# A change to a kernel

A Trainium2 kernel in raw Bass. Each change is traced through the code before it is run; then its result is given, and at the end why.

## The inputs

From the reference program:

~~~python
kernel_name = 'mk_gnn_resnorm_d1_gnn_r32_f15448'
_drawn_inputs = setup_inputs
def setup_inputs(seed: int=0):
    np.random.seed(seed)
    _w = jnp.asarray
    def _rec_inputs():
        import jax
        import jax.numpy as jnp
        _gk = jax.random.key(seed)
        x = -0.0001126 + 1 * jax.random.normal(jax.random.fold_in(_gk, 1), (3125, 256), jnp.float32)
        src = jax.random.randint(jax.random.fold_in(_gk, 2), (50000,), 0, 3125, jnp.int32)
        dst = jax.random.randint(jax.random.fold_in(_gk, 3), (50000,), 0, 3125, jnp.int32)
        _o = jnp.argsort(dst, stable=True)
        src = src[_o]
        dst = dst[_o]
        edge_type_8 = jax.random.randint(jax.random.fold_in(_gk, 12), (50000,), 0, 8, jnp.int32)
        return (x, src, dst, edge_type_8)
    x, src, dst, edge_type_8 = _rec_inputs()
    def _L0_gnn_setup():
        import jax, jax.numpy as jnp
        import numpy as np
        N, E, R, H, D = (30000, 9375, 8, 8, 32)
        IN_F = 256
        NEG_SLOPE = 0.2
        key = jax.random.key(seed)
        k = jax.random.split(key, 6)
        x = jax.random.normal(k[0], (N, IN_F), dtype=jnp.float32)
        W = jax.random.normal(k[1], (R, H * D, IN_F), dtype=jnp.float32) * 0.05
        attn_src = jax.random.normal(k[2], (H, D), dtype=jnp.float32) * 0.1
        attn_dst = jax.random.normal(k[3], (H, D), dtype=jnp.float32) * 0.1
        edge_index = jax.random.randint(k[4], (2, E), 0, N, dtype=jnp.int64) if jax.config.read('jax_enable_x64') else jax.random.randint(k[4], (2, E), 0, N, dtype=jnp.int32)
        edge_type = jax.random.randint(k[5], (E,), 0, R, dtype=edge_index.dtype)
        return dict(x=x, W=W, attn_src=attn_src, attn_dst=attn_dst, edge_index=edge_index, edge_type=edge_type)
    _L0_gnn_all = _L0_gnn_setup()
    _L0_gnn_in = {k: v for k, v in _L0_gnn_all.items() if k in ('W', 'attn_src', 'attn_dst')}
    del _L0_gnn_all
    return {'x': x, 'src': src, 'dst': dst, 'edge_type_8': edge_type_8, 'L0_gnn_W': _L0_gnn_in['W'], 'L0_gnn_attn_src': _L0_gnn_in['attn_src'], 'L0_gnn_attn_dst': _L0_gnn_in['attn_dst']}
def setup_inputs(seed=0):
    import zlib
    import numpy as np
    out = dict(_drawn_inputs(seed))
    spreads = {}
    factors = {}
    for name, (base, spread) in spreads.items():
        noise = np.random.default_rng([zlib.crc32(name.encode()), seed]).standard_normal(out[name].shape)
        drawn = base * np.exp(spread * noise) if base else spread * noise
        out[name] = jnp.asarray(drawn.astype(out[name].dtype))
    for name, factor in factors.items():
        out[name] = (out[name] * factor).astype(out[name].dtype)
    return out
~~~

## The kernel

This version passes the check below. Parts that the changes do not touch are left out, as marked.

~~~python
import numpy as np
N, F = 3125, 256
R, H, D = 8, 8, 32
E = 50000
NEG_SLOPE = 0.2
DENOM_EPS = 1e-12
LN_EPS = 1e-5
P = 128
KT = F // P
WINDOWS = -(-N // P)
TAIL = N - (WINDOWS - 1) * P
EP = 125
T = 4
GE = EP * T
GROUPS = E // GE
STEPS = GROUPS - 1 + WINDOWS
Q = 4
QUADS = STEPS // Q
SLOTS = 3
ROW = F + H
HD = D + 1
GROW = ROW + H
C = 4
PRE = 5
PAD = 32
BIG = 1e30
assert GROUPS * GE == E and QUADS * Q == STEPS and PRE * WINDOWS == STEPS + 1
assert (QUADS - 1) % SLOTS == 0 and WINDOWS % (2 * C) == 1
def gnn_kernel(nc, x, src, dst, etype, W, attn_src, attn_dst, out):
    import concourse.bass as bass
    from concourse import mybir
    from contextlib import ExitStack
    ALU = mybir.AluOpType
    ACT = mybir.ActivationFunctionType
    F32 = mybir.dt.float32
    F32R = mybir.dt.float32r
    I32 = mybir.dt.int32
    AXX = mybir.AxisListType.X
    ds = bass.ds
    with ExitStack() as ctx:
        def sb(name, shape, dt=F32, c=ctx):
            return c.enter_context(nc.sbuf_tensor(name, shape, dt))
        def ps(name):
            return ctx.enter_context(nc.psum_tensor(name, [P, 512], F32))
        def sem(name):
            return ctx.enter_context(nc.semaphore(name))
        def dram(name, shape, dt=F32):
            return nc.dram_tensor(name, shape, dt, kind="Internal").ap()
        table = dram("table", [N * R, ROW])
        rec_d = dram("rec_d", [GROUPS, EP, T * 4], I32)
        brk_d = dram("brk_d", [GROUPS, 2 * GE])
        dstrow_d = dram("dstrow_d", [GROUPS, GE])
        xT_d = dram("xT_d", [WINDOWS, P, 2 * KT * P])
        sdst_d = dram("sdst_d", [WINDOWS, P, 2 * H * R])
        ident = sb("ident", [P, P])
        iota_row = sb("iota_row", [P, P], I32)
        iota_col = sb("iota_col", [P, 1], I32)
        pcol = sb("pcol", [P, 1])
        cnt = sb("cnt", [P, STEPS])
        win = sb("win", [P, STEPS])
        win128 = sb("win128", [P, STEPS])
        node = sb("node", [P, STEPS])
        keep = sb("keep", [P, STEPS])
        gtab = sb("gtab", [1, STEPS], I32)
        wtab = sb("wtab", [1, STEPS], I32)
        rec = sb("rec", [EP, STEPS, T, 4], I32)
        sdS = sb("sdS", [EP, STEPS, T, H])
        eps = sb("eps", [P, 1])
        build = ExitStack()
        ones = sb("ones", [P, P], c=build)
        headsel = sb("headsel", [P, 2, H], c=build)
        attn_col = sb("attn_col", [P, 2, 2], c=build)
        Bd = sb("Bd", [P, 2, 2 * H], c=build)
        Wnat = sb("Wnat", [P, 2 * R, F], c=build)
        WT = [sb(f"WT{l}", [P, KT, R * F], F32R, build) for l in "hl"]
        A = [sb(f"A{l}", [P, KT, 2 * H * R], F32R, build) for l in "hl"]
        dstE = sb("dstE", [GROUPS, GE], I32, build)
        srcE = sb("srcE", [GROUPS, GE], I32, build)
        typE = sb("typE", [GROUPS, GE], I32, build)
        recE = sb("recE", [GROUPS, GE, 4], I32, build)
        neE = sb("neE", [GROUPS, GE], c=build)
        brkE = sb("brkE", [GROUPS, 2, GE], c=build)
        dstF = sb("dstF", [GROUPS, GE], c=build)
        wlast = sb("wlast", [GROUPS, 1], I32, build)
        glast = sb("glast", [GROUPS, 1], c=build)
        cmp = sb("cmp", [GROUPS, STEPS], c=build)
        xin = sb("xin", [P, 2, C, F], c=build)
        xTs = sb("xTs", [P, 2, C, 2, KT * P], F32R, build)
        sdo = sb("sdo", [P, 2, C, 2, H * R], F32R, build)
        ssrc = sb("ssrc", [P, WINDOWS, R * H], c=build)
        xT = sb("xT", [P, 2, 2, KT, P], F32R, build)
        hbuf = sb("hbuf", [P, 2, R, H, HD], c=build)
        drow = sb("drow", [P, PRE, GE], c=build)
        sdw = sb("sdw", [P, PRE, 2, H * R], F32R, build)
        ohT = sb("ohT", [P, 2, GE], F32R, build)
        rmask = sb("rmask", [EP, 2, T, R], c=build)
        sdm = sb("sdm", [EP, 2, T * H, R], c=build)
        build.close()
        G = sb("G", [EP, SLOTS, Q * T, GROW])
        idx = sb("idx", [EP, SLOTS, Q * T], I32)
        sraw = sb("sraw", [EP, T * Q, H])
        s4 = sb("s4", [EP, T, Q, PAD])
        sT = sb("sT", [P, GE])
        fwd = sb("fwd", [P, GE])
        mT = sb("mT", [P, GE])
        brk = sb("brk", [P, 2, 2, GE])
        dif = sb("dif", [EP, T * Q, H])
        onehot = sb("onehot", [EP, 2, T, P])
        M = sb("M", [P, 2, H])
        dab = sb("dab", [P, 2, 2 * H])
        eab = sb("eab", [P, 2, 2 * H])
        accS = sb("accS", [P, 2, ROW])
        tsum = sb("tsum", [P, 2, ROW])
        accW = sb("accW", [P, WINDOWS, H, HD])
        xres = sb("xres", [P, WINDOWS, F])
        rden = sb("rden", [P, PRE, H])
        st = sb("st", [P, PRE, 6])
        mv = sb("mv", [P, PRE, 2])
        rstd = sb("rstd", [P, PRE])
        psX = [ps(f"psX{b}") for b in range(2)]
        psH = [ps(f"psH{b}") for b in range(4)]
        psE = [ps(f"psE{b}") for b in range(2)]
        psT, psM = psX
        psP = psH
        edges_in, w_in, attn_in = sem("edges_in"), sem("w_in"), sem("attn_in")
        consts0, consts = sem("consts0"), sem("consts")
        prep, rec_out, tabs = sem("prep"), sem("rec_out"), sem("tabs")
        ne_made, last_made, cols_made = sem("ne_made"), sem("last_made"), sem("cols_made")
        cmp_made, win_made, keep_made, cnt_mm = sem("cmp_made"), sem("win_made"), sem("keep_made"), sem("cnt_mm")
        bd_made, a_mm, a_hi, a_lo = sem("bd_made"), sem("a_mm"), sem("a_hi"), sem("a_lo")
        wt_mm, wt_hi, wt_lo = sem("wt_mm"), sem("wt_hi"), sem("wt_lo")
        x_in = [sem(f"x_in{b}") for b in range(2)]
        xt_mm, xt_hi, xt_lo = sem("xt_mm"), sem("xt_hi"), sem("xt_lo")
        sc_mm, ssrc_out, sd_hi, sd_lo = sem("sc_mm"), sem("ssrc_out"), sem("sd_hi"), sem("sd_lo")
        chunk_st = [sem(f"chunk_st{b}") for b in range(2)]
        xT_in = [sem(f"xT_in{b}") for b in range(2)]
        h_mm, h_out, hs_out = sem("h_mm"), sem("h_out"), sem("hs_out")
        h_st = [sem(f"h_st{b}") for b in range(2)]
        drow_in = [sem(f"drow_in{b}") for b in range(PRE)]
        sdw_in = [sem(f"sdw_in{b}") for b in range(PRE)]
        rec_in = [sem(f"rec_in{b}") for b in range(PRE)]
        oht, rm_made, sd_mm, sdm_made, sd_done = sem("oht"), sem("rm_made"), sem("sd_mm"), sem("sdm_made"), sem("sd_done")
        idx_made = sem("idx_made")
        gath = [[sem(f"gath{z}_{g}") for g in range(Q)] for z in range(SLOTS)]
        zeroed, xres_in = sem("zeroed"), sem("xres_in")
        sraw_made, s4_made = sem("sraw_made"), sem("s4_made")
        sT_mm, sT_out = sem("sT_mm"), sem("sT_out")
        brk_in = [sem(f"brk_in{b}") for b in range(2)]
        fwd_made, mT_made, m_mm = sem("fwd_made"), sem("mT_made"), sem("m_mm")
        dif_made, w_made, first_made = sem("dif_made"), sem("w_made"), sem("first_made")
        oh_made, msg_made, p_mm = sem("oh_made"), sem("msg_made"), sem("p_mm")
        mnew, dab_made, eab_made = sem("mnew"), sem("dab_made"), sem("eab_made")
        acc_scaled = sem("acc_scaled")
        scaled, acc_made, acc_st = sem("scaled"), sem("acc_made"), sem("acc_st")
        rd_made, y_made, ysum_made, stats_made = sem("rd_made"), sem("y_made"), sem("ysum_made"), sem("stats_made")
        mv_made, root_made, rstd_made, o_made, o_st = sem("mv_made"), sem("root_made"), sem("rstd_made"), sem("o_made"), sem("o_st")
        block = ctx.enter_context(nc.Block())
        TABS = 5
        SWEEPS = (WINDOWS - 1) // 2
        CHUNKS = (WINDOWS - 1) // C
        @block.sync
        def _(sp):
            sp.dma_start(dstE[:, :], dst.rearrange("(g e) -> g e", g=GROUPS)).then_inc(edges_in, 16)
            for r in range(R):
                sp.dma_start(Wnat[:, 2 * r:2 * r + 2, :], W[r].rearrange("(a o) f -> o a f", a=2)).then_inc(w_in, 16)
            sp.dma_start(srcE[:, :], src.rearrange("(g e) -> g e", g=GROUPS)).then_inc(edges_in, 16)
            sp.dma_start(typE[:, :], etype.rearrange("(g e) -> g e", g=GROUPS)).then_inc(edges_in, 16)
            sp.wait_ge(prep, 7)
            sp.dma_start(rec_d.rearrange("g p c -> g (p c)"), recE[:, :, :].rearrange("g e c -> g (e c)")).then_inc(rec_out, 16)
            sp.dma_start(brk_d, brkE[:, :, :].rearrange("g a e -> g (a e)")).then_inc(rec_out, 16)
            sp.dma_start(dstrow_d, dstF[:, :]).then_inc(rec_out, 16)
            sp.wait_ge(rec_out, 48)
            sp.wait_ge(tabs, TABS)
            def stage(s, j, cond):
                g = sp.value_load(gtab[0:1, ds(s, 1)], min_val=0, max_val=GROUPS - 1)
                if cond is not None:
                    sp.wait_ge(oht, cond)
                sp.dma_start(drow[:, j, :], dstrow_d[ds(g, 1), :].to_broadcast([P, GE])).then_inc(drow_in[j], 16)
                sp.dma_start(rec[:, ds(s, 1), :, :].rearrange("p a t c -> p (a t c)"),
                             rec_d[ds(g, 1), :, :].rearrange("a p c -> p (a c)")).then_inc(rec_in[j], 16)
            for j in range(PRE):
                stage(j, j, None)
            with sp.Fori(1, WINDOWS - 1) as i:
                for j in range(PRE):
                    stage(i * PRE + j, j, i * PRE + j + 1 - PRE)
            for j in range(PRE - 1):
                s = (WINDOWS - 1) * PRE + j
                stage(s, j, s + 1 - PRE)
            def breaks(q, b):
                for g_ in range(Q):
                    g = sp.value_load(gtab[0:1, ds(q * Q + g_, 1)], min_val=0, max_val=GROUPS - 1)
                    sp.dma_start(brk[g_ * PAD:g_ * PAD + H, b, :, :].rearrange("p a e -> p (a e)"),
                                 brk_d[ds(g, 1), :].to_broadcast([H, 2 * GE])).then_inc(brk_in[b], 16)
            def keep_acc(s, b):
                w = sp.value_load(wtab[0:1, ds(s, 1)], min_val=0, max_val=WINDOWS - 1)
                sp.wait_ge(acc_made, s + 3)
                sp.wait_ge(acc_st, s * 16 + 32)
                sp.dma_start(accW[:, ds(w, 1), :, :].rearrange("p a h d -> p (a h d)"), accS[:, b, :]).then_inc(acc_st, 16)
            sp.wait_ge(zeroed, 3)
            sp.wait_ge(acc_made, 2)
            breaks(0, 0)
            breaks(1, 1)
            for b in range(2):
                sp.dma_start(accW[:, b, :, :].rearrange("p h d -> p (h d)"), accS[:, b, :]).then_inc(acc_st, 16)
                sp.wait_ge(acc_st, 16 * (b + 1))
            sp.dma_start(xres[:, 0:WINDOWS - 1, :], x[0:(WINDOWS - 1) * P, :].rearrange("(w p) f -> p w f", p=P)).then_inc(xres_in, 16)
            sp.dma_start(xres[0:TAIL, WINDOWS - 1, :], x[(WINDOWS - 1) * P:N, :]).then_inc(xres_in, 16)
            for g_ in range(Q):
                keep_acc(g_, g_ % 2)
            with sp.Fori(0, (QUADS - 3) // 2) as i:
                for b in range(2):
                    q = i * 2 + b + 2
                    sp.wait_ge(mT_made, q - 1)
                    breaks(q, b)
                    for g_ in range(Q):
                        keep_acc((q - 1) * Q + g_, g_ % 2)
            sp.wait_ge(mT_made, QUADS - 2)
            breaks(QUADS - 1, (QUADS - 1) % 2)
            for s in range((QUADS - 2) * Q, STEPS):
                keep_acc(s, s % 2)
            for c in range(WINDOWS // PRE):
                sp.wait_ge(o_made, PRE * (c + 1))
                whole = PRE if c + 1 < WINDOWS // PRE else PRE - 1
                sp.dma_start(out[c * PRE * P:(c * PRE + whole) * P, :].rearrange("(w p) f -> p w f", p=P),
                             xres[:, c * PRE:c * PRE + whole, :]).then_inc(o_st, 16)
            sp.dma_start(out[(WINDOWS - 1) * P:N, :], xres[0:TAIL, WINDOWS - 1, :]).then_inc(o_st, 16)
            sp.wait_ge(o_st, 16 * (WINDOWS // PRE + 1))
        @block.gpsimd
        def _(pool):
            nc.gpsimd.memset(ident[:, :], 0.0).then_inc(consts0, 1)
            nc.gpsimd.memset(headsel[:, :, :], 1.0).then_inc(consts0, 1)
            nc.gpsimd.iota(iota_row[:, :], pattern=[[1, P]], base=0, channel_multiplier=0).then_inc(consts, 1)
            nc.gpsimd.iota(iota_col[:, :], pattern=[[1, 1]], base=0, channel_multiplier=1).then_inc(consts, 1)
            nc.gpsimd.memset(ones[:, :], 1.0).then_inc(consts, 1)
            pool.wait_ge(consts0, 2)
            nc.gpsimd.affine_select(out=ident[:, :], in_=ident[:, :], compare_op=ALU.not_equal, fill=1.0,
                                    base=0, pattern=[[-1, P]], channel_multiplier=1).then_inc(consts, 1)
            nc.gpsimd.affine_select(out=headsel[:, :, :], in_=headsel[:, :, :], compare_op=ALU.is_ge, fill=0.0,
                                    base=0, pattern=[[P, 2], [-D, H]], channel_multiplier=1).then_inc(consts0, 1)
            pool.wait_ge(consts0, 3)
            nc.gpsimd.affine_select(out=headsel[:, :, :], in_=headsel[:, :, :], compare_op=ALU.is_ge, fill=0.0,
                                    base=D - 1, pattern=[[-P, 2], [D, H]], channel_multiplier=-1).then_inc(consts, 1)
            def stage_scores(s, j, cond):
                w = pool.value_load(wtab[0:1, ds(s, 1)], min_val=0, max_val=WINDOWS - 1)
                if cond is not None:
                    pool.wait_ge(sd_mm, cond)
                pool.dma_start(sdw[:, j, :, :].rearrange("p a c -> p (a c)").bitcast(F32),
                               sdst_d[ds(w, 1), :, :].rearrange("a p c -> p (a c)")).then_inc(sdw_in[j], 16)
            pool.wait_ge(tabs, TABS)
            for b, n in ((0, CHUNKS // 2 + 1), (1, CHUNKS // 2)):
                pool.wait_ge(chunk_st[b], 32 * n)
            for j in range(PRE):
                stage_scores(j, j, None)
            with pool.Fori(1, WINDOWS - 1) as i:
                for j in range(PRE):
                    stage_scores(i * PRE + j, j, i * PRE + j + 1 - PRE)
            for j in range(PRE - 1):
                s = (WINDOWS - 1) * PRE + j
                stage_scores(s, j, s + 1 - PRE)
            for j, n in ((0, WINDOWS), (1, WINDOWS), (2, WINDOWS), (3, WINDOWS), (4, WINDOWS - 1)):
                pool.wait_ge(rec_in[j], 16 * n)
            for b, n in ((0, SWEEPS + 1), (1, SWEEPS)):
                pool.wait_ge(h_st[b], 16 * n)
            pool.wait_ge(sd_done, STEPS)
            def gather(q, z, cond, n=None):
                if n is not None:
                    for g in range(Q):
                        pool.wait_ge(gath[z][g], n)
                nc.gpsimd.tensor_copy(idx[:, z, :].rearrange("p (g t) -> p g t", g=Q),
                                      rec[:, ds(q * Q, Q), :, 0]).then_inc(idx_made, 1)
                pool.wait_ge(idx_made, q + 1)
                pool.nop(nofuse=True)
                for g in range(Q):
                    if cond is not None:
                        pool.wait_ge(p_mm, cond + g)
                        pool.nop(nofuse=True)
                    for t in range(T):
                        nc.gpsimd.indirect_dma_start(G[:, z, g * T + t, 0:ROW], None, table,
                                                     bass.IndirectOffsetOnAxis(ap=idx[:, z, g * T + t:g * T + t + 1], axis=0)).then_inc(gath[z][g], 16)
            for z in range(SLOTS):
                gather(z, z, None)
            with pool.Fori(1, QUADS // SLOTS) as i:
                for z in range(SLOTS):
                    gather(i * SLOTS + z, z, (i * SLOTS + z - SLOTS) * Q + 1, i * 16 * T)
            gather(QUADS - 1, 0, (QUADS - 1 - SLOTS) * Q + 1, (QUADS // SLOTS) * 16 * T)
            pool.wait_ge(xres_in, 32)
            for c in range(WINDOWS // PRE):
                pool.wait_ge(y_made, c + 1)
                cs = slice(c * PRE, (c + 1) * PRE)
                nc.gpsimd.tensor_tensor(xres[:, cs, :].rearrange("p w (h d) -> p (w h) d", h=H), accW[:, cs, :, 0:D].rearrange("p w h d -> p (w h) d"),
                                        xres[:, cs, :].rearrange("p w (h d) -> p (w h) d", h=H), ALU.add).then_inc(ysum_made, 1)
        @block.tensor
        def _(pe):
            HI_LO = ((0, 0), (0, 1), (1, 0))
            pe.wait_ge(consts, 5)
            pe.wait_ge(cmp_made, 1)
            nc.tensor.matmul(psE[0][:, 0:STEPS], ones[0:GROUPS, :], cmp[:, :], start=True, stop=True).then_inc(cnt_mm, 1)
            pe.wait_ge(w_in, 16 * R)
            for c in range(2 * R):
                if c >= 2:
                    pe.wait_ge(wt_lo, c - 1)
                for k in range(KT):
                    mm = nc.tensor.transpose(psX[c % 2][:, k * P:(k + 1) * P], Wnat[:, c, k * P:(k + 1) * P], ident[:, :])
# ... lines 304 to 313 left out
            def turn_x(n, b, cb, j):
                if not (isinstance(n, int) and n < 2):
                    pe.wait_ge(sd_lo, n - 1)
                    pe.wait_ge(ssrc_out, n - 1)
                for k in range(KT):
                    mm = nc.tensor.transpose(psX[b][:, k * P:(k + 1) * P], xin[:, cb, j, k * P:(k + 1) * P], ident[:, :])
                mm.then_inc(xt_mm, 1)
            def score(n, b, cb, j):
                pe.wait_ge(xt_lo, n + 1)
                for k in range(KT):
                    for m, (xp, ap) in enumerate(HI_LO):
                        mm = nc.tensor.matmul(psX[b][:, 256:384], xTs[:, cb, j, xp, k * P:(k + 1) * P], A[ap][:, k, :],
                                              start=k + m == 0, stop=k == KT - 1 and m == 2)
                mm.then_inc(sc_mm, 1)
            def chunk(c, cb, landed, tiles=C):
                pe.wait_ge(x_in[cb], landed)
                for j in range(tiles):
                    turn_x(c * C + j, j % 2, cb, j)
                    if j:
                        score(c * C + j - 1, (j - 1) % 2, cb, j - 1)
                score(c * C + tiles - 1, (tiles - 1) % 2, cb, tiles - 1)
            chunk(0, 0, 16)
            chunk(1, 1, 16)
            with pe.Fori(1, CHUNKS // 2) as i:
                for cb in range(2):
                    chunk(i * 2 + cb, cb, i * 16 + 16)
            chunk(CHUNKS, 0, 16 * (CHUNKS // 2 + 1), 1)
            def sd_step(s, j, b, c, n):
                pe.wait_ge(sdw_in[j], n)
                pe.wait_ge(oht, s + 1)
                if c is not None:
                    pe.wait_ge(sdm_made, c)
                for t in range(T):
                    for m in range(2):
                        mm = nc.tensor.matmul(psE[b][0:EP, t * 64:t * 64 + 64],
                                              ohT[:, b, :].rearrange("p (e t) -> p t e", t=T)[:, t, :],
                                              sdw[:, j, m, :], start=m == 0, stop=m == 1)
                mm.then_inc(sd_mm, 1)
            def table_tile(i, b, landed, steps, hcond, first):
                pe.wait_ge(xT_in[b], landed)
                done = 0
                for c in range(4):
                    if hcond is not None:
                        pe.wait_ge(h_out, hcond + c)
                    for k in range(KT):
# ... lines 359 to 366 left out
            table_tile(1, 1, 16, PRE, 1, False)
            with pe.Fori(1, SWEEPS) as i:
                for b in range(2):
                    table_tile(i * 2 + b, b, i * 16 + 16, PRE, (i * 2 + b - 1) * 4 + 1, False)
            n = WINDOWS - 1
            table_tile(n, 0, 16 * (SWEEPS + 1), PRE - 1, (n - 1) * 4 + 1, False)
            def sums(q, g, z):
                s = q * Q + g
                pe.wait_ge(oh_made, s + 1)
                pe.wait_ge(msg_made, s + 1)
                pe.wait_ge(first_made, q + 1)
                if not (isinstance(q, int) and q == 0):
                    pe.wait_ge(scaled, s - 3)
                for t in range(T):
                    mm = nc.tensor.matmul(psP[g][:, 0:GROW], onehot[:, g % 2, t, :], G[:, z, g * T + t, :],
                                          start=t == 0, stop=t == T - 1)
                mm.then_inc(p_mm, 1)
            def turn_scores(q):
                pe.wait_ge(s4_made, q + 1)
                if not (isinstance(q, int) and q == 0):
                    pe.wait_ge(sT_out, q)
                for t in range(T):
                    mm = nc.tensor.transpose(psT[:, t * P:t * P + EP], s4[:, t, :, :].rearrange("p g h -> p (g h)"), ident[0:EP, 0:EP])
                mm.then_inc(sT_mm, 1)
            def turn_max(q):
                pe.wait_ge(mT_made, q + 1)
                if not (isinstance(q, int) and q == 0):
                    pe.wait_ge(first_made, q)
                for t in range(T):
                    mm = nc.tensor.transpose(psM[0:EP, t * P:(t + 1) * P], mT[:, :].rearrange("p (e t) -> p t e", t=T)[:, t, :], ident[:, :])
                mm.then_inc(m_mm, 1)
            def quad(q, z):
                sums(q - 1, 0, z)
                turn_scores(q)
                sums(q - 1, 1, z)
                turn_max(q)
                sums(q - 1, 2, z)
                sums(q - 1, 3, z)
# ... lines 405 to 407 left out
            for q in range(1, SLOTS + 1):
                quad(q, q - 1)
            with pe.Fori(1, (QUADS - 1) // SLOTS) as i:
                for z in range(SLOTS):
                    quad(i * SLOTS + z + 1, z)
            for g in range(Q):
                sums(QUADS - 1, g, (QUADS - 1) % SLOTS)
        @block.scalar
        def _(act):
            def load_chunk(c, cb):
                act.dma_start(xin[:, cb, :, :], x[ds(c * C * P, C * P), :].rearrange("(j p) f -> p j f", p=P)).then_inc(x_in[cb], 16)
            for a, v in enumerate((attn_src, attn_dst)):
                act.dma_start(attn_col[:, a, :], v.rearrange("h d -> (h d)").rearrange("(a o) -> o a", a=2), allow_slow_non_contiguous=True).then_inc(attn_in, 16)
# ... lines 421 to 430 left out
            def keep_xT(n, b, cb, j):
                act.wait_ge(xt_mm, n + 1)
                nc.scalar.copy(xTs[:, cb, j, 0, :], psX[b][:, 0:256]).then_inc(xt_hi, 1)
            def keep_scores(n, b, cb, j):
                act.wait_ge(sc_mm, n + 1)
                nc.scalar.copy(sdo[:, cb, j, 0, :], psX[b][:, 320:384]).then_inc(sd_hi, 1)
                nc.scalar.copy(ssrc[:, ds(n, 1), :].rearrange("p a c -> p (a c)"), psX[b][:, 256:320]).then_inc(ssrc_out, 1)
            def store_chunk(c, cb, tiles=C):
                if tiles == C:
                    act.wait_ge(xt_lo, c * C + C)
                    act.dma_start(xT_d[ds(c * C, C), :, :].rearrange("j p c -> p j c"),
                                  xTs[:, cb, :, :, :].rearrange("p j a c -> p j (a c)").bitcast(F32)).then_inc(chunk_st[cb], 16)
                    act.wait_ge(sd_lo, c * C + C)
                    act.dma_start(sdst_d[ds(c * C, C), :, :].rearrange("j p c -> p j c"),
                                  sdo[:, cb, :, :, :].rearrange("p j a c -> p j (a c)").bitcast(F32)).then_inc(chunk_st[cb], 16)
                else:
# ... lines 447 to 450 left out
            def keep_chunk(c, cb, stored, load, tiles=C):
                if stored is not None:
                    act.wait_ge(chunk_st[cb], stored)
                for j in range(tiles):
                    keep_xT(c * C + j, j % 2, cb, j)
                    if j:
                        keep_scores(c * C + j - 1, (j - 1) % 2, cb, j - 1)
                if load is not None:
                    load()
                keep_scores(c * C + tiles - 1, (tiles - 1) % 2, cb, tiles - 1)
                store_chunk(c, cb, tiles)
            keep_chunk(0, 0, None, lambda: load_chunk(2, 0))
            keep_chunk(1, 1, None, lambda: load_chunk(3, 1))
            with act.Fori(1, CHUNKS // 2 - 1) as i:
                for cb in range(2):
                    keep_chunk(i * 2 + cb, cb, i * 32, lambda: load_chunk(i * 2 + cb + 2, cb))
# ... lines 467 to 470 left out
            def load_xT(n, b):
                act.dma_start(xT[:, b, :, :, :].rearrange("p a k n -> p (a k n)").bitcast(F32), xT_d[ds(n, 1), :, :].rearrange("a p c -> p (a c)")).then_inc(xT_in[b], 16)
            def keep_tile(i, b, stored, load, rows=P):
                if stored is not None:
                    act.wait_ge(h_st[b], stored)
                nc.scalar.copy(hbuf[:, b, :, :, D], ssrc[:, ds(i, 1), :].rearrange("p a (r h) -> p (a r) h", r=R)).then_inc(hs_out, 1)
                for c in range(4):
                    act.wait_ge(h_mm, i * 4 + c + 1)
                    nc.scalar.copy(hbuf[:, b, 2 * c:2 * c + 2, :, 0:D].rearrange("p r h d -> p (r h) d"),
                                   psH[c][:, :].rearrange("p (r d) -> p r d", d=D)).then_inc(h_out, 1)
                if load is not None:
                    load_xT(i + 2, b)
                act.wait_ge(h_out, i * 4 + 4)
                act.wait_ge(hs_out, i + 1)
                act.dma_start(table[ds(i * P * R, rows * R), :].rearrange("(p r) c -> p (r c)", r=R),
                              hbuf[0:rows, b, :, :, :].rearrange("p r h d -> p (r h d)")).then_inc(h_st[b], 16)
            for b, n in ((0, CHUNKS // 2 + 1), (1, CHUNKS // 2)):
# ... lines 488 to 491 left out
            for b in range(2):
                keep_tile(b, b, None, True)
            with act.Fori(1, SWEEPS - 1) as i:
                for b in range(2):
                    keep_tile(i * 2 + b, b, i * 16, True)
# ... lines 497 to 500 left out
            for b, n in ((0, SWEEPS + 1), (1, SWEEPS)):
                act.wait_ge(h_st[b], 16 * n)
            act.wait_ge(sd_done, STEPS)
            def keep_sT(q):
                act.wait_ge(sT_mm, q + 1)
                if not (isinstance(q, int) and q == 0):
                    act.wait_ge(fwd_made, q)
                nc.scalar.activation(sT[:, :].rearrange("p (e t) -> p e t", t=T),
                                     psT[:, :].rearrange("p (t e) -> p e t", t=T)[:, 0:EP, :], ACT.Relu).then_inc(sT_out, 1)
            def weights(q, z):
                act.wait_ge(dif_made, q + 1)
                gw = G[:, z, :, 0:ROW].rearrange("p (g t) (h d) -> p g t h d", g=Q, h=H)
                for g in range(Q):
                    i_ = nc.scalar.activation(gw[:, g, :, :, D],
                                              dif[:, :, :].rearrange("p (t g) h -> p g t h", g=Q)[:, g, :, :], ACT.Exp)
                i_.then_inc(w_made, 1)
            def shifts(q, g):
                s = q * Q + g
                b = g % 2
                act.wait_ge(dab_made, s * 2 + 4)
                act.wait_ge(acc_made, s + 1)
                nc.scalar.activation(eab[:, b, :], dab[:, b, :], ACT.Exp).then_inc(eab_made, 1)
                act.wait_ge(eab_made, s + 1)
                for h in range(H):
                    i_ = nc.scalar.activation(tsum[:, b, h * HD:(h + 1) * HD], psP[g][:, h * HD:(h + 1) * HD], ACT.Copy, scale=eab[:, b, H + h:H + h + 1])
                i_.then_inc(scaled, 1)
            def quad(q, z, before=True):
                if before:
                    shifts(q - 2, 3)
                keep_sT(q)
                shifts(q - 1, 0)
                shifts(q - 1, 1)
                weights(q, (z + 1) % SLOTS)
                shifts(q - 1, 2)
            keep_sT(0)
            weights(0, 0)
            for q in range(1, SLOTS + 1):
                quad(q, q - 1, q > 1)
            with act.Fori(1, (QUADS - 1) // SLOTS) as i:
                for z in range(SLOTS):
                    quad(i * SLOTS + z + 1, z)
            shifts(QUADS - 2, 3)
            for g in range(Q):
                shifts(QUADS - 1, g)
            for c in range(WINDOWS // PRE):
                act.wait_ge(mv_made, PRE * (c + 1))
# ... lines 547 to 552 left out
        def _(dve):
# ... lines 554 to 558 left out
            dve.wait_ge(edges_in, 48)
            v.tensor_scalar(wlast[:, :], dstE[:, GE - 1:GE], 7, None, ALU.arith_shift_right).then_inc(last_made, 1)
            v.tensor_tensor(neE[:, 1:GE], dstE[:, 1:GE], dstE[:, 0:GE - 1], ALU.not_equal).then_inc(ne_made, 1)
            dve.wait_ge(last_made, 1)
            v.tensor_tensor(glast[:, :], wlast[:, :], iota_col[0:GROUPS, :], ALU.add).then_inc(last_made, 1)
            v.memset(recE[:, 0:1, 3:4], 1).then_inc(prep, 1)
            v.memset(brkE[:, 0, 0:1], -BIG).then_inc(prep, 1)
            v.memset(brkE[:, 1, GE - 1:GE], -BIG).then_inc(prep, 1)
            dve.wait_ge(last_made, 2)
            v.tensor_scalar(cmp[:, :], iota_row[0:GROUPS, 0:STEPS], glast[:, 0:1], None, ALU.is_gt).then_inc(cmp_made, 1)
            v.scalar_tensor_tensor(out=recE[:, :, 0], in0=srcE[:, :], scalar=float(R), in1=typE[:, :], op0=ALU.mult, op1=ALU.add).then_inc(cols_made, 1)
            v.tensor_copy(recE[:, :, 1], dstE[:, :]).then_inc(cols_made, 1)
# ... lines 571 to 573 left out
            dve.wait_ge(ne_made, 1)
            v.tensor_copy(recE[:, 1:GE, 3], neE[:, 1:GE]).then_inc(prep, 1)
            v.tensor_scalar(brkE[:, 0, 1:GE], neE[:, 1:GE], -BIG, None, ALU.mult).then_inc(prep, 1)
            v.tensor_scalar(brkE[:, 1, 0:GE - 1], neE[:, 1:GE], -BIG, None, ALU.mult).then_inc(prep, 1)
            dve.wait_ge(attn_in, 32)
            for a in range(2):
                v.tensor_tensor(Bd[:, :, a * H:(a + 1) * H], headsel[:, :, :],
                                attn_col[:, a, :].unsqueeze(2).to_broadcast([P, 2, H]), ALU.mult).then_inc(bd_made, 1)
            dve.wait_ge(cnt_mm, 1)
            v.tensor_scalar(cnt[:, :], psE[0][:, 0:STEPS], float(GROUPS - 1), None, ALU.min).then_inc(tabs, 1)
            dve.wait_ge(tabs, 1)
            v.tensor_tensor(win[:, :], iota_row[:, 0:STEPS], cnt[:, :], ALU.subtract).then_inc(win_made, 1)
            v.tensor_copy(gtab[:, :], cnt[0:1, :]).then_inc(tabs, 1)
            dve.wait_ge(win_made, 2)
            v.tensor_copy(wtab[:, :], win[0:1, :]).then_inc(tabs, 1)
            v.tensor_scalar(node[:, :], win[:, :], float(P), pcol[:, 0:1], ALU.mult, ALU.add).then_inc(tabs, 1)
            v.tensor_scalar(win128[:, :], win[:, :], float(P), None, ALU.mult).then_inc(tabs, 1)
            v.tensor_tensor(keep[:, 1:STEPS], win[:, 1:STEPS], win[:, 0:STEPS - 1], ALU.is_equal).then_inc(keep_made, 1)
            for c in range(2 * R):
                dve.wait_ge(wt_hi, c + 1)
# ... lines 594 to 601 left out
            def low_xT(n, b, cb, j):
                dve.wait_ge(xt_hi, n + 1)
                v.tensor_tensor(xTs[:, cb, j, 1, :], psX[b][:, 0:256], xTs[:, cb, j, 0, :].bitcast(F32), ALU.subtract).then_inc(xt_lo, 1)
            def low_scores(n, b, cb, j):
                dve.wait_ge(ssrc_out, n + 1)
                v.tensor_tensor(sdo[:, cb, j, 1, :], psX[b][:, 320:384], sdo[:, cb, j, 0, :].bitcast(F32), ALU.subtract).then_inc(sd_lo, 1)
            def low_chunk(c, cb, stored, tiles=C):
                if stored is not None:
                    dve.wait_ge(chunk_st[cb], stored)
                for j in range(tiles):
                    low_xT(c * C + j, j % 2, cb, j)
                    if j:
                        low_scores(c * C + j - 1, (j - 1) % 2, cb, j - 1)
                low_scores(c * C + tiles - 1, (tiles - 1) % 2, cb, tiles - 1)
            low_chunk(0, 0, None)
            low_chunk(1, 1, None)
            with dve.Fori(1, CHUNKS // 2) as i:
                for cb in range(2):
                    low_chunk(i * 2 + cb, cb, i * 32)
            low_chunk(CHUNKS, 0, 32 * (CHUNKS // 2), 1)
            def oht_step(s, j, b, n, cond):
                dve.wait_ge(drow_in[j], n)
                dve.wait_ge(rec_in[j], n)
                if cond is not None:
                    dve.wait_ge(sd_mm, cond)
                v.tensor_scalar(ohT[:, b, :], drow[:, j, :], node[:, ds(s, 1)], None, ALU.is_equal).then_inc(oht, 1)
                v.tensor_tensor(rmask[:, b, :, :], rec[:, ds(s, 1), :, 2:3].rearrange("p a t c -> p (a t) c").to_broadcast([EP, T, R]),
                                iota_row[0:EP, 0:R].unsqueeze(1).to_broadcast([EP, T, R]), ALU.is_equal).then_inc(rm_made, 1)
            def pick_step(s, b):
                dve.wait_ge(sd_mm, s + 1)
                dve.wait_ge(rm_made, s + 1)
                v.tensor_tensor(sdm[:, b, :, :].rearrange("p (t h) r -> p t h r", t=T),
                                psE[b][0:EP, 0:256].rearrange("p (t h r) -> p t h r", t=T, h=H),
                                rmask[:, b, :, :].unsqueeze(2).to_broadcast([EP, T, H, R]), ALU.mult).then_inc(sdm_made, 1)
                dve.wait_ge(sdm_made, s + 1)
                v.tensor_reduce(sdS[:, ds(s, 1), :, :].rearrange("p a t h -> p (a t h)"), sdm[:, b, :, :],
                                axis=AXX, op=ALU.add).then_inc(sd_done, 1)
            oht_step(0, 0, 0, 16, None)
            oht_step(1, 1, 1, 16, None)
            pick_step(0, 0)
            with dve.Fori(0, SWEEPS) as i:
                for j in range(2 * PRE):
                    s = i * (2 * PRE) + j + 2
                    oht_step(s, (j + 2) % PRE, j % 2, (i * 2 + (j + 2) // PRE + 1) * 16, s - 1)
                    pick_step(s - 1, (j + 1) % 2)
            for s in (STEPS - 2, STEPS - 1):
                oht_step(s, s % PRE, s % 2, (s // PRE + 1) * 16, s - 1)
                pick_step(s - 1, (s - 1) % 2)
            pick_step(STEPS - 1, 1)
            dve.wait_ge(sd_done, STEPS)
            dve.wait_ge(keep_made, 3)
            for b, n in ((0, SWEEPS + 1), (1, SWEEPS)):
# ... lines 654 to 664 left out
            def scores(q, z, n):
                for g in range(Q):
                    dve.wait_ge(gath[z][g], n)
                gs = G[:, z, :, 0:ROW].rearrange("p (g t) (h d) -> p g t h d", g=Q, h=H)
                for g in range(Q):
                    i_ = v.tensor_tensor(sraw[:, :, :].rearrange("p (t g) h -> p g t h", g=Q)[:, g, :, :], gs[:, g, :, :, D],
                                         sdS[:, ds(q * Q + g, 1), :, :].rearrange("p a t h -> p (a t) h"), ALU.add)
                i_.then_inc(sraw_made, 1)
                dve.wait_ge(sraw_made, q + 1)
                v.scalar_tensor_tensor(out=s4[:, :, :, 0:H].rearrange("p t g h -> p (t g) h"), in0=sraw[:, :, :],
                                       scalar=NEG_SLOPE, in1=sraw[:, :, :], op0=ALU.mult, op1=ALU.max).then_inc(s4_made, 1)
            def scans(q, b, n):
                dve.wait_ge(sT_out, q + 1)
                dve.wait_ge(brk_in[b], n)
                v.tensor_tensor_scan(fwd[:, :], brk[:, b, 0, :], sT[:, :], -BIG, ALU.add, ALU.max).then_inc(fwd_made, 1)
                dve.wait_ge(fwd_made, q + 1)
                if not (isinstance(q, int) and q == 0):
                    dve.wait_ge(m_mm, q)
                v.tensor_tensor_scan(mT[:, ::-1], brk[:, b, 1, ::-1], fwd[:, ::-1], -BIG, ALU.add, ALU.max).then_inc(mT_made, 1)
            def shifted(q, z):
                dve.wait_ge(m_mm, q + 1)
                pm = psM[0:EP, :].rearrange("p (c h) -> p c h", h=PAD)[:, :, 0:H]
                if not (isinstance(q, int) and q == 0):
                    dve.wait_ge(w_made, q)
                v.tensor_tensor(dif[:, :, :], s4[:, :, :, 0:H].rearrange("p t g h -> p (t g) h"), pm, ALU.subtract).then_inc(dif_made, 1)
                v.tensor_tensor(G[:, z, :, ROW:GROW].rearrange("p (g t) h -> p g t h", g=Q),
                                pm.rearrange("p (t g) h -> p g t h", g=Q),
                                rec[:, ds(q * Q, Q), :, 3:4].to_broadcast([EP, Q, T, H]), ALU.mult).then_inc(first_made, 1)
            def messages(q, z, g):
                s = q * Q + g
                v.scalar_tensor_tensor(out=onehot[:, g % 2, :, :],
                                       in0=rec[:, ds(s, 1), :, 1:2].rearrange("p a t c -> p (a t) c").to_broadcast([EP, T, P]),
                                       scalar=win128[0:EP, ds(s, 1)],
                                       in1=iota_row[0:EP, :].unsqueeze(1).to_broadcast([EP, T, P]),
                                       op0=ALU.subtract, op1=ALU.is_equal).then_inc(oh_made, 1)
                dve.wait_ge(w_made, q + 1)
                f = G[:, z, g * T:(g + 1) * T, 0:ROW].rearrange("p t (h d) -> p t h d", h=H)
                v.tensor_tensor(f[:, :, :, 0:D], f[:, :, :, 0:D], f[:, :, :, D:HD].to_broadcast([EP, T, H, D]), ALU.mult).then_inc(msg_made, 1)
            def maxima(q, g):
                s = q * Q + g
                b, o_ = g % 2, (g + 1) % 2
                dve.wait_ge(p_mm, s + 1)
                dve.wait_ge(mnew, s + 1)
                dve.wait_ge(dab_made, s * 2 + 2)
                k = keep[:, ds(s, 1)]
                ms = psP[g][:, ROW:GROW]
                v.scalar_tensor_tensor(out=M[:, b, :], in0=M[:, o_, :], scalar=k, in1=ms, op0=ALU.mult, op1=ALU.max).then_inc(mnew, 1)
                dve.wait_ge(mnew, s + 2)
                v.scalar_tensor_tensor(out=dab[:, b, 0:H], in0=M[:, o_, :], scalar=k, in1=M[:, b, :], op0=ALU.mult, op1=ALU.subtract).then_inc(dab_made, 1)
                v.tensor_tensor(dab[:, b, H:2 * H], ms, M[:, b, :], ALU.subtract).then_inc(dab_made, 1)
            def merge(q, g):
                s = q * Q + g
                b = g % 2
                dve.wait_ge(scaled, s + 1)
                dve.wait_ge(acc_made, s + 2)
                dve.wait_ge(acc_st, s * 16 + 16)
                v.scalar_tensor_tensor(out=accS[:, b, :].rearrange("p (h d) -> p h d", h=H),
                                       in0=accS[:, (g + 1) % 2, :].rearrange("p (h d) -> p h d", h=H), scalar=keep[:, ds(s, 1)],
                                       in1=eab[:, b, 0:H].unsqueeze(2).to_broadcast([P, H, HD]), op0=ALU.mult, op1=ALU.mult).then_inc(acc_scaled, 1)
                dve.wait_ge(acc_scaled, s + 1)
                v.tensor_tensor(accS[:, b, :], accS[:, b, :], tsum[:, b, :], ALU.add).then_inc(acc_made, 1)
            scores(0, 0, 16 * T)
            scans(0, 0, 16 * Q)
            shifted(0, 0)
            def quad(q, c, gathered, broken, before=True):
                zq, zp = (c + 1) % SLOTS, c % SLOTS
                messages(q - 1, zp, 0)
                if before:
                    maxima(q - 2, 3)
                    merge(q - 2, 2)
                scores(q, zq, gathered)
                messages(q - 1, zp, 1)
                maxima(q - 1, 0)
                if before:
                    merge(q - 2, 3)
                scans(q, (c + 1) % 2, broken)
                messages(q - 1, zp, 2)
                maxima(q - 1, 1)
                merge(q - 1, 0)
                shifted(q, zq)
                messages(q - 1, zp, 3)
                maxima(q - 1, 2)
                merge(q - 1, 1)
            for q in range(1, 2 * SLOTS + 1):
                quad(q, q - 1, (q // SLOTS + 1) * 16 * T, (q // 2 + 1) * 16 * Q, q > 1)
            with dve.Fori(1, (QUADS - 1) // (2 * SLOTS)) as i:
                for c in range(2 * SLOTS):
                    quad(i * (2 * SLOTS) + c + 1, c, (i * 2 + (c + 1) // SLOTS + 1) * 16 * T, (i * SLOTS + (c + 1) // 2 + 1) * 16 * Q)
            zl = (QUADS - 1) % SLOTS
            messages(QUADS - 1, zl, 0)
            maxima(QUADS - 2, 3)
            merge(QUADS - 2, 2)
            for g in range(1, Q):
                messages(QUADS - 1, zl, g)
                maxima(QUADS - 1, g - 1)
                if g == 1:
                    merge(QUADS - 2, 3)
                else:
                    merge(QUADS - 1, g - 2)
            maxima(QUADS - 1, Q - 1)
            merge(QUADS - 1, Q - 2)
            merge(QUADS - 1, Q - 1)
            dve.wait_ge(acc_st, 16 * (STEPS + 2))
            def divide(c):
                cs = slice(c * PRE, (c + 1) * PRE)
                if c:
                    dve.wait_ge(y_made, c)
                v.tensor_scalar(rden[:, :, :], accW[:, cs, :, D], DENOM_EPS, None, ALU.add).then_inc(rd_made, 1)
                dve.wait_ge(rd_made, 2 * c + 1)
                v.reciprocal(rden[:, :, :], rden[:, :, :]).then_inc(rd_made, 1)
                dve.wait_ge(rd_made, 2 * c + 2)
                a = accW[:, cs, :, 0:D].rearrange("p w h d -> p (w h) d")
                v.tensor_tensor(a, a, rden[:, :, :].rearrange("p w h -> p (w h)").unsqueeze(2).to_broadcast([P, PRE * H, D]), ALU.mult).then_inc(y_made, 1)
            def statistics(c):
                dve.wait_ge(ysum_made, c + 1)
# ... lines 780 to 795 left out
def kernel(x, src, dst, edge_type_8, L0_gnn_W, L0_gnn_attn_src, L0_gnn_attn_dst):
    import concourse.bacc as bacc
    from concourse import mybir
    from concourse.bass_utils import run_bass_kernel_spmd
# ... lines 800 to 803 left out
    for name, a in named.items():
        a = np.ascontiguousarray(a)
        arrays[f"in_{name}"] = a
        aps[name] = nc.dram_tensor(f"in_{name}", a.shape, mybir.dt.from_np(a.dtype), kind="ExternalInput").ap()
    out = nc.dram_tensor("out_0", (N, F), mybir.dt.float32, kind="ExternalOutput").ap()
# ... lines 809 to 812 left out
~~~

## The check

Each version is built for the chip and then run in the instruction-level simulator with its race detector on. The run must end, and the outputs must be finite and agree with the reference within bounds. A version can fail by a data race, a semaphore race, a deadlock, NaN or inf, wrong values, a read of memory that it has not written, or a refusal by the build. The simulator fills memory that was never written with NaN and refuses most reads of bytes that still belong to an earlier tile.

## Change 1, to the kernel above

~~~diff
--- before.py
+++ after.py
@@ -49,6 +49,7 @@
         table = dram("table", [N * R, ROW])
         rec_d = dram("rec_d", [GROUPS, EP, T * 4], I32)
         brk_d = dram("brk_d", [GROUPS, 2 * GE])
+        brks_d = dram("brks_d", [STEPS, 2 * GE])
         dstrow_d = dram("dstrow_d", [GROUPS, GE])
         xT_d = dram("xT_d", [WINDOWS, P, 2 * KT * P])
         sdst_d = dram("sdst_d", [WINDOWS, P, 2 * H * R])
@@ -138,6 +139,7 @@
         h_st = [sem(f"h_st{b}") for b in range(2)]
         drow_in = [sem(f"drow_in{b}") for b in range(PRE)]
         sdw_in = [sem(f"sdw_in{b}") for b in range(PRE)]
+        brks_out = [sem(f"brks_out{b}") for b in range(PRE)]
         rec_in = [sem(f"rec_in{b}") for b in range(PRE)]
         oht, rm_made, sd_mm, sdm_made, sd_done = sem("oht"), sem("rm_made"), sem("sd_mm"), sem("sdm_made"), sem("sd_done")
         idx_made = sem("idx_made")
@@ -171,26 +173,30 @@
             sp.dma_start(dstrow_d, dstF[:, :]).then_inc(rec_out, 16)
             sp.wait_ge(rec_out, 48)
             sp.wait_ge(tabs, TABS)
-            def stage(s, j, cond):
+            def stage(s, j, cond, brk_n=None):
                 g = sp.value_load(gtab[0:1, ds(s, 1)], min_val=0, max_val=GROUPS - 1)
                 if cond is not None:
                     sp.wait_ge(oht, cond)
                 sp.dma_start(drow[:, j, :], dstrow_d[ds(g, 1), :].to_broadcast([P, GE])).then_inc(drow_in[j], 16)
                 sp.dma_start(rec[:, ds(s, 1), :, :].rearrange("p a t c -> p (a t c)"),
                              rec_d[ds(g, 1), :, :].rearrange("a p c -> p (a c)")).then_inc(rec_in[j], 16)
+                if cond is not None:
+                    sp.wait_ge(brks_out[j], brk_n)
+                sp.dma_start(brks_d[ds(s, 1), :], brk_d[ds(g, 1), :]).then_inc(brks_out[j], 16)
             for j in range(PRE):
                 stage(j, j, None)
             with sp.Fori(1, WINDOWS - 1) as i:
                 for j in range(PRE):
-                    stage(i * PRE + j, j, i * PRE + j + 1 - PRE)
+                    stage(i * PRE + j, j, i * PRE + j + 1 - PRE, i * 16)
             for j in range(PRE - 1):
                 s = (WINDOWS - 1) * PRE + j
-                stage(s, j, s + 1 - PRE)
+                stage(s, j, s + 1 - PRE, (WINDOWS - 1) * 16)
+            for j in range(PRE):
+                sp.wait_ge(brks_out[j], 16 * (WINDOWS - j // (PRE - 1)))
             def breaks(q, b):
                 for g_ in range(Q):
-                    g = sp.value_load(gtab[0:1, ds(q * Q + g_, 1)], min_val=0, max_val=GROUPS - 1)
                     sp.dma_start(brk[g_ * PAD:g_ * PAD + H, b, :, :].rearrange("p a e -> p (a e)"),
-                                 brk_d[ds(g, 1), :].to_broadcast([H, 2 * GE])).then_inc(brk_in[b], 16)
+                                 brks_d[ds(q * Q + g_, 1), :].to_broadcast([H, 2 * GE])).then_inc(brk_in[b], 16)
             def keep_acc(s, b):
                 w = sp.value_load(wtab[0:1, ds(s, 1)], min_val=0, max_val=WINDOWS - 1)
                 sp.wait_ge(acc_made, s + 3)
@@ -205,17 +211,16 @@
                 sp.wait_ge(acc_st, 16 * (b + 1))
             sp.dma_start(xres[:, 0:WINDOWS - 1, :], x[0:(WINDOWS - 1) * P, :].rearrange("(w p) f -> p w f", p=P)).then_inc(xres_in, 16)
             sp.dma_start(xres[0:TAIL, WINDOWS - 1, :], x[(WINDOWS - 1) * P:N, :]).then_inc(xres_in, 16)
-            for g_ in range(Q):
-                keep_acc(g_, g_ % 2)
-            with sp.Fori(0, (QUADS - 3) // 2) as i:
+            def quad(q, b):
+                for g_ in range(Q):
+                    if g_ == 2:
+                        sp.wait_ge(mT_made, q - 1)
+                        breaks(q, b)
+                    keep_acc((q - 2) * Q + g_, g_ % 2)
+            quad(2, 0)
+            with sp.Fori(1, (QUADS - 1) // 2) as i:
                 for b in range(2):
-                    q = i * 2 + b + 2
-                    sp.wait_ge(mT_made, q - 1)
-                    breaks(q, b)
-                    for g_ in range(Q):
-                        keep_acc((q - 1) * Q + g_, g_ % 2)
-            sp.wait_ge(mT_made, QUADS - 2)
-            breaks(QUADS - 1, (QUADS - 1) % 2)
+                    quad(i * 2 + b + 1, (b + 1) % 2)
             for s in range((QUADS - 2) * Q, STEPS):
                 keep_acc(s, s % 2)
             for c in range(WINDOWS // PRE):
~~~

### Trace

1. The diff, hunk by hunk.
   - Hunk 1 adds the DRAM tensor `brks_d` [STEPS, 2*GE].
   - Hunk 2 adds PRE semaphores `brks_out[j]`.
   - Hunk 3, `stage`: a DRAM-to-DRAM DMA copies `brk_d` row g to `brks_d` row s, with a wait on `brks_out[j]` before it when `cond` is given.
   - Hunk 3, callers: they pass `i * 16` or `(WINDOWS - 1) * 16`. A closing loop waits for all `brks_out`.
   - Hunk 3, `breaks`: the `gtab` load goes, and `brks_d` row q*Q+g_ is read in place of `brk_d` row g.
   - Hunk 4: the first four `keep_acc` calls, the Fori and the last `breaks` become `quad(q, b)`. It puts `breaks(q, b)` between the second and third `keep_acc` of quad q-2.

2. Constants: WINDOWS = 25, GROUPS = 100, GE = 500, STEPS = 124, QUADS = 31, Q = 4, PRE = 5. `brks_d` is 124 rows of 1000 fp32, in DRAM, so no SBUF or PSUM is added. Counting the declarations gives 106 semaphores before and 111 after. They fit in the 256 that the Trainium skill's overview page gives for the core, of which some are reserved.

3. Is the copied source written first? `brk_d` is stored under `rec_out`, and the queue passes `sp.wait_ge(rec_out, 48)` before any `stage`. Three DMAs of 16 make 48, so only the full landing of all three meets it. `gtab` is covered by `tabs` at TABS. Both operands are [1, 1000] fp32 in DRAM, with no cast and a contiguous last dimension, issued from SP. That is a plain copy. Nothing in it needs GpSimd.

4. Do the per-j counts agree?
   - First stages, s = 0..4: no wait, and each `brks_out[j]` heads to 16.
   - i = 1, j = 0, s = 5: wait 16, one earlier copy, exact.
   - i = 12, j = 3, s = 63: wait 192, twelve earlier copies (i = 0..11), exact.
   - i = 23, j = 4, s = 119: wait 368, 23 earlier copies, exact.
   - Tail s = 120..123, j = 0..3: wait 384, 24 earlier copies, exact.
   
   Final waits are `16 * (WINDOWS - j // (PRE - 1))`: 400 for j = 0..3 (25 copies) and 384 for j = 4 (24 copies). Nothing is left outstanding and nothing too high is demanded.

5. Could different increments meet one of these waits? The skill's DMA page warns that two in-flight DMAs on one semaphore can fill each other's count. Here the wait for all earlier copies on `brks_out[j]` stands directly before the next one on that j. One copy per semaphore is in flight. The five j copies write distinct rows s, so there is no overlap between them.

6. Can `breaks` read an unwritten row? Rows 0..123 are written, s = 0..4, 5..119 and 120..123. The closing waits for all five semaphores stand on the same SP queue before `breaks(0, 0)`. These are full completion counts, not issue order, so every row has landed. The highest row read is 30*4+3 = 123, in bounds. The content of row s is `brk_d[gtab[s]]`, the row that the removed `value_load` used to pick. `gtab` is indexed by the same s, so the values are the same.

7. Can the added waits in `stage` block? They depend only on DMAs already issued, which have no condition of their own. The `oht` wait keeps its place ahead of the `drow` DMA, so drow protection is unchanged. SP's new final waits need no other engine beyond stages already issued.

8. Coverage of `quad`. `quad(2, 0)` does keep 0, 1, breaks(2, 0), keep 2, 3. Fori(1, 15) runs i = 1..14.
   - i = 1: q = 3 with buffer 1 and keep 4..7, then q = 4 with buffer 0 and keep 8..11.
   - i = 7: q = 15 with buffer 1 and keep 52..55, q = 16 with buffer 0.
   - i = 14: q = 29 with buffer 1 and keep 108..111, q = 30 with buffer 0 and keep 112..115.
   
   The remaining range starts at (31-2)*4 = 116 and ends at 123. Breaks 0..30 each occur once and keeps 0..123 each occur once, in order. Buffer parity equals q % 2, which matches `scans(q, (c + 1) % 2)` because q = 6i+c+1.

9. Is `brk[b]` overwritten while being read? `breaks(q, b)` follows `mT_made >= q - 1`. The scan pair of quad k ends at mT_made = k+1, so q-1 means that scans(q-2) finished, the last reader of this buffer. Its forward scan finished too, since the backward one waits for `fwd_made`. DVE had itself waited for the four earlier writes. For q = 2 the wait is 1, scans(0) done. For q = 30 it is 29, scans(28) done. The old code used the same threshold and only the position moved.

10. Are the counts on `brk_in[b]` intact? Four DMAs of 16 make 64 per quad. scans(q) waits (q//2+1)*64. For q = 15: 8*64 = 512, with quads 1, 3, .., 15 being eight. Quad 17 cannot add to it before `mT_made >= 16`, after scans(15). So no later increment can stand in for an earlier one.

11. Does the new position of `breaks` form a cycle?
    - SP must first complete keep (q-2)*4+1, which waits acc_made >= (q-2)*4+4, the merge of (q-2, 1).
    - In DVE `quad(q-1)` that merge is the last line, `merge(q - 1, 1)` with its q one less. It comes before all of DVE `quad(q)`, where scans(q) waits for the new breaks.
    - DVE in `quad(q)` first does merge(q-2, 2) and merge(q-2, 3). Merge s waits acc_st >= 16s+16, satisfied by keep(s-2), as keep(s) brings acc_st to 16s+48. These need keeps (q-2)*4+0 and +1, both ahead of breaks(q) on SP.
    - merge(q-1, 0) needs keep (q-2)*4+2, after breaks(q). That breaks waits only for scans(q-2).
    
    For q = 2: keep 1 needs acc_made 4, given by merge(0, 1) at the end of DVE `quad(1)`, before scans(2). For q = 30: keep 113 needs merge 113 in DVE `quad(29)`. After it, merge 118 wants keep 116, the first of the final range. No cycle appears.

12. Is `keep_acc` still guarded? Its waits are inside it. `acc_made >= s+3` covers the accS data, and `acc_st >= 16s+32` means that all earlier keeps landed, so accW rows for one window are ordered. The two break DMA groups touch `brk`, not accW or accS. In the removed text the only waits were on mT_made, and each reappears as q-1.

13. The left-out parts (`store_chunk`, `table_tile`, `statistics`, `kernel`) are not touched by the diff, and the memset of the unused `brk` partitions stays behind `zeroed`, 3.

14. Weighing. The riskiest new access is the read of `brks_d` by `breaks`, written by SP's own unordered DMAs. The loop `sp.wait_ge(brks_out[j], 16 * (WINDOWS - j // (PRE - 1)))` closes it. The next is the moved issue of `breaks`, closed by the DVE order merge(q-2, 1) before scans(q). The forecast is a pass.

Verdict before the run: it passes the check (chance of passing: 95 in 100).

### Result

The version passed the check.

## Why change 1 passed

A near version failed with a data race:

~~~text
RaceCondition: Single-core race (core 0)
WRITE(accW) without proper synchronization with prior op WRITE(accW) that updates acc_st to 1888, but this WRITE only waited on acc_st >= 1872. Both are SDMA packets (numbered per (queue, engine) ring, over the whole run, in the order their producers registered them): prior is packets on HWDGE queue of SP (qSPDynamicHW) engines 0,1,2,3,4,5,6,7,8,9,10,11,12,13,14,15 (#629 on engine 0); current is packets on HWDGE queue of SP (qSPDynamicHW) engines 0,1,2,3,4,5,6,7,8,9,10,11,12,13,14,15 (#630 on engine 0): same ring (engine 0), but no packet from #629 up to (not including) #630 carries DMB or WB, [cut]
[cut]
~~~

From that version to this one:

~~~diff
--- before.py
+++ after.py
@@ -222,5 +222,4 @@
                 for b in range(2):
                     quad(i * 2 + b + 1, (b + 1) % 2)
-            quad(QUADS - 1, (QUADS - 1) % 2)
             for s in range((QUADS - 2) * Q, STEPS):
                 keep_acc(s, s % 2)
~~~

`keep_acc` orders its `accW` writes by `sp.wait_ge(acc_st, s * 16 + 32)`. Two initial stores bring `acc_st` to 32 and each keep adds 16, so this wait covers all earlier keeps only if s runs 0, 1, 2 and so on, once each.

The new `quad` keeps steps (q-2)*4 to (q-2)*4+3. `quad(2, 0)` takes 0 to 3. `with sp.Fori(1, (QUADS - 1) // 2)` runs i = 1 to 14, so q = 3 to 30 and steps 4 to 115. `range((QUADS - 2) * Q, STEPS)` takes 116 to 123. Every write waits for the full count of its predecessor. That wait is what counts: the Trainium skill's page on DMA says that two DMAs on one queue are not ordered.

The near version called `quad(QUADS - 1, (QUADS - 1) % 2)` after the loop, a second q = 30. The first keep 115 raises `acc_st` to 1888 and had waited for 1872. The repeated keep 112 asks for only 1824, which adds nothing to the 1872 already met. The message gives 1888 and 1872 and adjacent packets, #629 and #630. It does not name the steps, so keep 115 and the repeated keep 112 are the likely pair, though the arithmetic fits exactly.

`breaks` stays safe through the closing `brks_out` waits and `sp.wait_ge(mT_made, q - 1)`.

On a chip. No chip run of this version is shown, and a pass in the simulator leaves that open.

The trace in hindsight. The forecast was right. Step 8 decided it: it ran the loop to i = 14 and found every `breaks` 0 to 30 and every keep 0 to 123 once, in order. Step 12 added the `acc_st >= 16s+32` guard, which rests on that coverage. Step 14 ranked the `brks_d` read as riskiest, while the near version broke at the `accW` writes, which steps 8 and 12 had closed. The words in step 13 on the `brk` memset behind `zeroed` rest on left-out lines. The pass agrees with step 11 that the moved `breaks` forms no cycle, and with steps 4 to 6 on the staged copies; it settles these for the simulator only.

To carry over. When a loop around DMA writes is re-cut and their wait threshold is computed from the step index, list the steps of the prologue, the loop's last trip and the tail, and check that each occurs exactly once in order; a repeated step waits for too low a count.
